# A change to a kernel

A Trainium2 kernel in Tile for eight cores. Each change is traced through the code before it is run; then its result is given, and at the end why.

## The inputs

From the reference program:

~~~python
kernel_name = 'mk_adaln_d2_jaxref_r8_6ee58f'
~~~

The reference program's inputs, by name, type and shape, before any split over the cores:

~~~text
L0_attn_x_bld: bfloat16 [32, 256, 128]
L0_attn_Wq: bfloat16 [128, 16, 64]
L0_attn_Wkv_down: bfloat16 [128, 32]
L0_attn_Wk_up: bfloat16 [32, 16, 64]
L0_attn_Wv_up: bfloat16 [32, 16, 64]
L0_attn_Wout: bfloat16 [16, 64, 128]
L0_ffn_sg_w: bfloat16 [256, 128]
L0_ffn_su_w: bfloat16 [256, 128]
L0_ffn_sd_w: bfloat16 [128, 256]
L0_ffn_router_w: bfloat16 [8, 128]
L0_ffn_routing_bias: bfloat16 [8]
L0_ffn_wg: bfloat16 [8, 256, 128]
L0_ffn_wu: bfloat16 [8, 256, 128]
L0_ffn_wd: bfloat16 [8, 128, 256]
L0_c: bfloat16 [32, 128]
L0_wmod: bfloat16 [128, 768]
L1_attn_W_z: bfloat16 [128, 128]
L1_attn_W_params: bfloat16 [96, 128]
L1_attn_conv_w: bfloat16 [128, 1, 4]
L1_attn_W_dt: bfloat16 [128, 64]
L1_attn_b_dt: bfloat16 [128]
L1_attn_A_log: bfloat16 [128, 16]
L1_attn_D: bfloat16 [128]
L1_attn_W_out: bfloat16 [128, 128]
L1_ffn_W_r: bfloat16 [128, 128]
L1_ffn_W_k: bfloat16 [128, 128]
L1_ffn_W_v: bfloat16 [128, 128]
L1_ffn_mu_r: bfloat16 [128]
L1_ffn_mu_k: bfloat16 [128]
L1_c: bfloat16 [32, 128]
L1_wmod: bfloat16 [128, 768]
~~~

## The kernel

This version passes the check below. Parts that the changes do not touch are left out, as marked.

~~~python
import numpy as np
import concourse.bass as bass
import concourse.tile as tile
from concourse import mybir
F32, F16, BF16 = mybir.dt.float32, mybir.dt.float16, mybir.dt.bfloat16
AF = mybir.ActivationFunctionType
ALU = mybir.AluOpType
AX = mybir.AxisListType
NB = 4
T = 256
NT = NB * T
ALL = [list(range(8))]
def input_shard_spec():
    b = ("core_a", "core_b", "hbm")
    return {
        "L0_attn_x_bld": (b, None, None),
        "L0_c": (b, None),
        "L1_c": (b, None),
    }
def kernel(tc, ins, outs):
    nc = tc.nc
    ins = {k: v[:] for k, v in ins.items()}
    out = outs[0][:]
    V, S, G, PE, SP = nc.vector, nc.scalar, nc.gpsimd, nc.tensor, nc.sync
    with tc.tile_pool(name="const", bufs=1) as cp, \
         tc.tile_pool(name="work", bufs=2) as wp, \
         tc.tile_pool(name="ps1", bufs=2, space=bass.MemoryType.PSUM) as p1, \
         tc.tile_pool(name="ps2", bufs=2, space=bass.MemoryType.PSUM) as p2, \
         tc.tile_pool(name="psa", bufs=2, space=bass.MemoryType.PSUM) as pa, \
         tc.tile_pool(name="dram", bufs=1, space=bass.MemoryType.DRAM) as dp:
        def ps1(dt=F32):
            return p1.tile([128, 512 if dt == F32 else 1024], dt, name="ps1", tag="ps1")
        def ps2(dt=F32):
            return p2.tile([128, 2, 512 if dt == F32 else 1024], dt, name="ps2", tag="ps2")
        def psa(dt=F32):
            return pa.tile([128, 512], dt, name="psa", tag="psa")
        def ct(shape, dt, name):
            return cp.tile(shape, dt, name=name)
        cT = ct([128, 8], BF16, "cT")
        xb = ct([128, 8, 128], BF16, "xb")
        xsrc = ins["L0_attn_x_bld"].rearrange("b (p t) d -> p b (t d)", t=2)
        xv = xb[:].rearrange("p (b t) d -> p b (t d)", t=2)
        with nc.allow_non_contiguous_dma(reason="tiny"):
            S.dma_start(out=cT[:, 0:4], in_=ins["L0_c"].rearrange("b d -> d b"))
            S.dma_start(out=cT[:, 4:8], in_=ins["L1_c"].rearrange("b d -> d b"))
        S.dma_start(out=xv[:, 0:2], in_=xsrc[:, 0:2])
# ... lines 47 to 49 left out
        G.dma_start(out=wmod[0][:], in_=ins["L0_wmod"])
        G.dma_start(out=wmod[1][:], in_=ins["L1_wmod"])
        wout = ct([128, 8, 128], BF16, "wout")
        G.dma_start(out=wout[:], in_=ins["L0_attn_Wout"].rearrange("(g two) k o -> (two k) g o", two=2))
        def tr(name, src, shape):
            t = ct(shape, BF16, name)
            SP.dma_start_transpose(out=t[:], in_=src)
            return t
# ... lines 58 to 62 left out
        rwT = ct([128, 8], BF16, "rwT")
        rbias = ct([128, 8], BF16, "rbias")
        cw = ct([128, 4], BF16, "cw")
        wdt = ct([128, 64], BF16, "wdt")
        vecs = ct([128, 4], BF16, "vecs")
# ... lines 68 to 88 left out
        wvvT = tr("wvvT", ins["L1_ffn_W_v"], [128, 128])
        idf = ct([128, 128], F32, "idf")
        V.memset(idf[:], 0.0)
        G.affine_select(out=idf[:], in_=idf[:], compare_op=ALU.not_equal, fill=1.0, base=0,
                        pattern=[[-1, 128]], channel_multiplier=1)
        idh = ct([128, 128], F16, "idh")
        V.memset(idh[:], 0.0)
        G.affine_select(out=idh[:], in_=idh[:], compare_op=ALU.not_equal, fill=1.0, base=0,
                        pattern=[[-1, 128]], channel_multiplier=1)
        ones32 = ct([128, 32], BF16, "ones32")
        V.memset(ones32[:], 1.0)
        mhalf = ct([128, 4], F32, "mhalf")
        V.memset(mhalf[:], -0.5)
        cf = ct([128, 8], F32, "cf")
        V.tensor_copy(out=cf[:], in_=cT[:])
        th = ct([128, 8], F32, "th")
        S.activation(out=th[:], in_=cf[:], func=AF.Exp, scale=-1.0)
        sc = ct([128, 8], F32, "sc")
        V.tensor_scalar_add(out=th[:], in0=th[:], scalar1=1.0)
        V.reciprocal(out=th[:], in_=th[:])
        V.tensor_tensor(out=sc[:], in0=cf[:], in1=th[:], op=ALU.mult)
        sc3 = ct([128, 2, 3, 4], BF16, "sc3")
# ... lines 111 to 122 left out
        V.reduce_sum(out=mod[:].rearrange("p l j b -> p (l j) b"), in_=pm[:, 0:144].rearrange("p (lj k b) -> p lj b k", k=3, b=4), axis=AX.X)
        modv = mod[:].rearrange("p l (h j) b -> p j (l h) b", j=3)
        V.tensor_scalar_add(out=modv[:, 1], in0=modv[:, 1], scalar1=1.0)
        sg = ct([128, 4, 4], F32, "sg")
        V.tensor_scalar(out=sg[:], in0=modv[:, 2], scalar1=0.0, scalar2=2.0, op0=ALU.is_ge, op1=ALU.mult)
        V.tensor_scalar_add(out=sg[:], in0=sg[:], scalar1=-1.0)
        V.tensor_tensor(out=modv[:, 2], in0=modv[:, 2], in1=sg[:], op=ALU.mult)
        V.tensor_scalar_max(out=modv[:, 2], in0=modv[:, 2], scalar1=0.25)
        V.tensor_tensor(out=modv[:, 2], in0=modv[:, 2], in1=sg[:], op=ALU.mult)
        gate = ct([128, 4, 4, 128], F32, "gate")
        gm = ct([128, 4, 4], F32, "gm")
        gscr = dp.tile([4, 4, 128], F32, name="gscr")
        V.tensor_copy(out=gm[:], in_=modv[:, 2])
        V.tensor_scalar_mul(out=gm[:, 3], in0=gm[:, 3], scalar1=0.5)
# ... lines 137 to 140 left out
        wqk = ct([128, 4, 128], F16, "wqk")
        pq = ps2()
# ... lines 143 to 147 left out
        S.mul(out=wqk[:].rearrange("p (a g) m -> p a (g m)", a=2), in_=pq[:, :, 0:256], mul=0.125)
        wkv4 = ct([128, 4, 32], BF16, "wkv4")
        V.tensor_copy(out=wkv4[:], in_=wkvd[:].unsqueeze(1).broadcast_to([128, 4, 32]))
        w2 = ct([128, 4, 128], F16, "w2")
        def make_w2():
            pw = ps2()
            for s_ in range(16):
                g, r = s_ // 4, s_ % 4
                o, j = 64 * (g // 2), (g % 2) * 4 + r
                PE.matmul(pw[32 * r:32 * r + 32, g // 2, (g % 2) * 128:(g % 2) * 128 + 128], lhsT=wvT[o:o + 64, j, :], rhs=wout[o:o + 64, j, :],
                          start=True, stop=True)
            S.copy(out=w2[:].rearrange("p (a g) m -> p a (g m)", a=2), in_=pw[:, :, 0:256])
# ... lines 160 to 162 left out
        def ln(gr, src, dt=F16, act=False, ps=ps1):
            mv = wp.tile([128, 4, 2], F32, name="mv", tag="mv")
            for t in range(4):
                st = wp.tile([128, 6], F32, name="st", tag="st", bufs=4)
                V.bn_stats(out=st[:], in_=src[:, 4 * gr + t, :])
                V.bn_aggr(out=mv[:, t, :], in_=st[:])
            rs = wp.tile([128, 4], F32, name="rs", tag="rs")
            if act:
                S.activation(out=rs[:], in_=mv[:, :, 1], func=AF.Ln, bias=epst[:, 0:1])
                S.activation(out=rs[:], in_=rs[:], func=AF.Exp, scale=-0.5)
            else:
                G.tensor_scalar(out=rs[:], in0=mv[:, :, 1], scalar1=1e-5, scalar2=None, op0=ALU.add)
                G.tensor_tensor(out=rs[:], in0=rs[:], in1=mhalf[:], op=ALU.pow)
            xn = wp.tile([128, 4, 128], dt, name="xn", tag="xn" + str(dt), bufs=1 if dt == F32 else 2)
            for t in range(4):
                V.tensor_scalar(out=xn[:, t, :], in0=src[:, 4 * gr + t, :], scalar1=mv[:, t, 0:1],
                                scalar2=rs[:, t:t + 1], op0=ALU.subtract, op1=ALU.mult)
            def trans():
                pt = ps(dt)
                for t in range(4):
                    PE.transpose(out=pt[:, t * 128:(t + 1) * 128], in_=xn[:, t, :],
                                 identity=(idf if dt == F32 else idh)[:])
                return pt[:, 0:512]
            return trans
        def nat(ap):
            return ap.rearrange("d (p t) -> d t p", t=2)
        def tp(ap):
            return ap.rearrange("d (t p) -> d t p", t=2)
        def resid(gr, gi, ps, src):
            tmp = wp.tile([128, 2, 2, 128], F32, name="tmp", tag="tmp", bufs=1)
            xs = x[:, 4 * gr:4 * gr + 4, :].rearrange("p (b t) d -> p b t d", t=2)
            V.tensor_tensor(out=tmp[:], in0=ps.rearrange("p (b t d) -> p b t d", b=2, t=2),
                            in1=gate[:, gi, 2 * gr:2 * gr + 2].unsqueeze(2).broadcast_to([128, 2, 2, 128]), op=ALU.mult)
            V.tensor_tensor(out=x[:, 4 * gr:4 * gr + 4, :], in0=src[:, 4 * gr:4 * gr + 4, :],
                            in1=tmp[:].rearrange("p b t d -> p (b t) d"), op=ALU.add)
        h1 = ct([128, NT], F16, "h1")
        qz = ct([128, 2, 8, 2, 256], BF16, "qz")
        qzv = qz[:].rearrange("p g r b d -> p (g r b d)").bitcast(F16).rearrange("p (k g c) -> p k g c", k=2, g=4)
        qT, zT = qzv[:, 0], qzv[:, 1]
        latT = ct([128, NT], F16, "latT")
        lat = ct([128, 8, 32], F16, "lat")
        def qk(gr):
            tr_ = ln(gr, xb, act=True)
            yield
            yield
            pt = tr_()
            yield
            for b in (2 * gr, 2 * gr + 1):
                c0 = b * T
                if gr:
                    V.tensor_scalar(out=nat(h1[:, c0:c0 + T]), in0=tp(pt[:, (b % 2) * T:(b % 2) * T + T]), scalar1=mod[:, 0, 1, b:b + 1],
                                    scalar2=mod[:, 0, 0, b:b + 1], op0=ALU.mult, op1=ALU.add)
                else:
                    S.activation(out=nat(h1[:, c0:c0 + T]), in_=tp(pt[:, (b % 2) * T:(b % 2) * T + T]), func=AF.Identity,
                                 scale=mod[:, 0, 1, b:b + 1], bias=mod[:, 0, 0, b:b + 1])
            yield
            c0 = gr * 512
            pl = ps1()
            PE.matmul(pl[:], lhsT=wkv4[:].rearrange("p a c -> p (a c)"), rhs=h1[:, c0:c0 + 512], start=True, stop=True)
            V.tensor_copy(out=latT[:, c0:c0 + 512], in_=pl[:])
            yield
            pl = ps1()
            for t in range(4):
                PE.matmul(pl[:, 32 * t:32 * t + 32], lhsT=h1[:, c0 + 128 * t:c0 + 128 * t + 128], rhs=wkvd[:],
                          start=True, stop=True)
            V.tensor_copy(out=lat[:, 4 * gr:4 * gr + 4, :].rearrange("p a c -> p (a c)"), in_=pl[:, 0:128])
            for g in range(4):
                yield
                pq = ps1()
                PE.matmul(pq[:], lhsT=wqk[:, g, :], rhs=h1[:, c0:c0 + 512], start=True, stop=True)
                V.tensor_copy(out=qT[:, g, c0:c0 + 512], in_=pq[:])
        po_of = {}
        marks = {}
        def attn_out(b):
            c0 = b * T
            gr = b // 2
            if b % 2 == 0:
                po_of[gr] = ps1()
            po = po_of[gr]
            for t in range(2):
                yield
                o = (b % 2) * 256 + t * 128
                for g in range(4):
                    PE.matmul(po[:, o:o + 128], lhsT=zT[:, g, c0 + t * 128:c0 + t * 128 + 128], rhs=w2[:, g, :],
                              start=(g == 0), stop=(g == 3))
            if b % 2:
                resid(gr, 0, po[:], xb)
        live = {}
        def attn_s(h):
            i, hh = h // 2, h % 2
            b, g = i // 4, i % 4
            c0 = b * T
            ps = ps2()
            for k in range(2):
                for j in range(2):
                    r = 32 * (hh * 2 + j)
                    if k == 0:
                        PE.matmul(ps[:, j, 0:256], lhsT=latT[r:r + 32, c0:c0 + 128], rhs=qT[r:r + 32, g, c0:c0 + T], start=True, stop=True)
                    else:
                        PE.matmul(ps[:, j, 256:384], lhsT=latT[r:r + 32, c0 + 128:c0 + 256], rhs=qT[r:r + 32, g, c0 + 128:c0 + T], start=True, stop=True)
            return ps
        def attn_e(h, ps):
            pp = wp.tile([128, 2, 512], BF16, name="pp", tag="pp", bufs=6)
            S.activation(out=pp[:, :, 0:384], in_=ps[:, :, 0:384], func=AF.Exp)
            dg = pp[:].rearrange("p j (k q) -> p j k q", q=256)[:, :, :, 0:128]
            marks["sel"] = G.affine_select(out=dg, in_=dg, compare_op=ALU.is_ge, fill=0.0, base=0,
                                           pattern=[[0, 2], [0, 2], [1, 128]], channel_multiplier=-1)
            live.setdefault(h // 2, []).append(pp)
        def attn_pv(i, k):
            b, g = i // 4, i % 4
            c0 = b * T
            if k == 0:
                live[i].append(psa())
            zd = live[i][2]
            for t in range(2):
                lh = lat[:, 2 * b + t, :] if k else ones32[:]
                for n in range(4):
                    r = 32 * n
                    src = live[i][n // 2][:, n % 2, 0:256] if t == 0 else live[i][n // 2][:, n % 2, 256:384]
                    PE.matmul(zd[r:r + 32, k * 256 + t * 128:k * 256 + 256], lhsT=lh, rhs=src, start=(t == 0), stop=(t == 1))
            if k == 0:
                rd = wp.tile([128, 256], F32, name="rd", tag="rd")
                live[i].append(rd)
                if i % 2:
                    V.reciprocal(out=rd[:], in_=zd[:, 0:256])
                else:
                    S.activation(out=rd[:], in_=zd[:, 0:256], func=AF.Ln)
                    S.activation(out=rd[:], in_=rd[:], func=AF.Exp, scale=-1.0)
            else:
                rd = live.pop(i)[3]
                marks["z"] = V.tensor_tensor(out=tp(zT[:, g, c0:c0 + T]), in0=nat(zd[:, 256:512]), in1=nat(rd[:]), op=ALU.mult)
        h2 = ct([128, NT], F16, "h2")
        wscr = dp.tile([2, 8, 512], F16, name="wscr")
        cscr = dp.tile([2, 16, 512], F16, name="cscr")
        cB = ct([128, 2, 16, 512], F16, "cB")
        rw32 = ct([128, 8], F32, "rw32")
        rb32 = ct([128, 8], F32, "rb32")
        NE = 9
        def router(gr):
            c0 = gr * 512
            tr_ = ln(gr, x, F32, act=(gr == 0))
            yield
            yield
            pt = tr_()
            yield
            h32 = wp.tile([128, 512], F32, name="h32", tag="h32", bufs=1)
            for b in (2 * gr, 2 * gr + 1):
                o = (b % 2) * T
                V.tensor_scalar(out=h32[:, o:o + T], in0=pt[:, o:o + T], scalar1=mod[:, 0, 4, b:b + 1], scalar2=mod[:, 0, 3, b:b + 1],
                                op0=ALU.mult, op1=ALU.add)
            G.tensor_copy(out=h2[:, c0:c0 + 512], in_=h32[:])
            yield
            pl = ps1()
            for t in range(4):
                PE.matmul(pl[:, t * 8:t * 8 + 8], lhsT=h32[:, t * 128:(t + 1) * 128], rhs=rw32[:], start=True, stop=True)
            yield
            lg = wp.tile([128, 4, 8], F32, name="lg", tag="lg")
            V.tensor_tensor(out=lg[:], in0=pl[:, 0:32].rearrange("p (t e) -> p t e", t=4),
                            in1=rb32[:].unsqueeze(1).broadcast_to([128, 4, 8]), op=ALU.add)
            pr = wp.tile([128, 4, 8], F32, name="pr", tag="pr")
            S.activation(out=pr[:], in_=lg[:], func=AF.Exp, scale=-1.0)
            m1 = wp.tile([128, 4], F32, name="m1", tag="m1")
            V.reduce_max(out=m1[:], in_=lg[:], axis=AX.X)
            l2 = wp.tile([128, 4, 8], F32, name="l2", tag="l2")
            fl = lambda a: a[:].rearrange("p a b -> p (a b)")
            bc = m1[:].unsqueeze(2).broadcast_to([128, 4, 8])
            V.tensor_tensor(out=l2[:], in0=lg[:], in1=bc, op=ALU.is_ge)
            V.scalar_tensor_tensor(out=fl(l2), in0=fl(l2), scalar=-1e30, in1=fl(lg), op0=ALU.mult, op1=ALU.add)
            V.reduce_max(out=m1[:], in_=l2[:], axis=AX.X)
            V.tensor_tensor(out=l2[:], in0=lg[:], in1=bc, op=ALU.is_ge)
            V.tensor_scalar_add(out=pr[:], in0=pr[:], scalar1=1.0)
            V.reciprocal(out=pr[:], in_=pr[:])
            V.tensor_tensor(out=pr[:], in0=pr[:], in1=l2[:], op=ALU.mult)
            V.reduce_sum(out=m1[:], in_=pr[:], axis=AX.X)
            V.reciprocal(out=m1[:], in_=m1[:])
            wt = wp.tile([128, 8, 4], F16, name="wt", tag="wt")
            V.tensor_tensor(out=wt[:].rearrange("p e t -> p t e"), in0=pr[:], in1=bc, op=ALU.mult)
            yield
            yield
            yield
            pw_ = ps1(F16)
            PE.transpose(out=pw_[0:32, 0:128], in_=wt[:].rearrange("p e t -> p (e t)"), identity=idh[:])
            wr = wp.tile([32, 128], F16, name="wr", tag="wr")
            V.tensor_copy(out=wr[:], in_=pw_[0:32, 0:128])
            SP.dma_start(out=wscr[gr].rearrange("e (t p) -> (e t) p", t=4), in_=wr[:])
            for q in range(4):
                SP.dma_start(out=cB[:, gr, 2 * q:2 * q + 2, :], in_=wscr[gr, 2 * q:2 * q + 2, :].partition_broadcast(128))
        def experts(gr):
            acc = psa()
            c0 = gr * 512
            hx = h2[:, c0:c0 + 512]
            W, sls, hes = {}, {}, {}
            def gate_up(e):
                if e == 0:
                    W[e] = sgT[:], suT[:], sdT[:], hx
                else:
                    o = (e - 1) * 256
                    xet = wp.tile([128, 512], F16, name="xe", tag="xe", bufs=3)
                    G.tensor_tensor(out=xet[:], in0=cB[:, gr, e - 1, :], in1=hx, op=ALU.mult)
                    W[e] = wgT[:, o:o + 256], wuT[:, o:o + 256], wdT[:, :, (e - 1) * 128:e * 128], xet[:]
                pg = ps2()
                sls[e] = wp.tile([128, 2, 512], F16, name="sl", tag="sl")
                for j in range(2):
                    PE.matmul(pg[:, j, :], lhsT=W[e][0][:, j * 128:(j + 1) * 128], rhs=hx, start=True, stop=True)
                marks["silu"] = S.activation(out=sls[e][:], in_=pg[:], func=AF.Silu)
            def up(e):
                hes[e] = wp.tile([128, 2, 512], F16, name="he", tag="he", bufs=3)
                for j in range(2):
                    pu = ps1()
                    marks["pe"] = PE.matmul(pu[:], lhsT=W[e][1][:, j * 128:(j + 1) * 128], rhs=W[e][3], start=True, stop=True)
                    marks["dve"] = V.tensor_tensor(out=hes[e][:, j, :], in0=pu[:], in1=sls[e][:, j, :], op=ALU.mult)
            def down(e):
                for t in range(4):
                    for j in range(2):
                        PE.matmul(acc[:, t * 128:(t + 1) * 128], lhsT=hes[e][:, j, t * 128:(t + 1) * 128], rhs=W[e][2][:, j, :],
                                  start=(e == 0 and t == 0 and j == 0), stop=(e == NE - 1 and j == 1), skip_group_check=True)
            gate_up(0)
            for e in range(NE):
                if e + 1 < NE:
                    gate_up(e + 1)
                up(e)
                if e:
                    down(e - 1)
                yield
            down(NE - 1)
            resid(gr, 1, acc[:], x)
        h3 = ct([128, NB, T + 3], F16, "h3")
        dcw = ct([128, 4, 128], F16, "dcw")
        wdtT = ct([64, 128], BF16, "wdtT")
        vf = ct([128, 4], F32, "vf")
        A = ct([128, 16], F32, "A")
        dgA = ct([128, 16, 128], BF16, "dgA")
        dgM = ct([128, 16, 128], BF16, "dgM")
        wrA = ct([128, 2, 128], F16, "wrA")
        wkA = ct([128, 2, 128], F16, "wkA")
        h4 = ct([128, NB, T + 1], F16, "h4")
        def ssm_consts():
            V.memset(h3[:, :, 0:3], 0.0)
            V.memset(h4[:, :, 0:1], 0.0)
            V.tensor_copy(out=rw32[:], in_=rwT[:])
            V.tensor_copy(out=rb32[:], in_=rbias[:])
            V.tensor_copy(out=vf[:], in_=vecs[:])
            idb = ct([128, 128], BF16, "idb")
            V.tensor_copy(out=idb[:], in_=idh[:])
            yield
            pt = ps1(BF16)
            PE.transpose(out=pt[0:64, 0:128], in_=wdt[:], identity=idb[:])
            V.tensor_copy(out=wdtT[:], in_=pt[0:64, 0:128])
            S.activation(out=A[:], in_=alog[:], func=AF.Exp)
            V.tensor_scalar_mul(out=A[:], in0=A[:], scalar1=-1.0)
            mk = ct([128, 16], F32, "mk")
            V.tensor_scalar(out=mk[:], in0=A[:], scalar1=-1e-5, scalar2=None, op0=ALU.is_gt)
            rA = ct([128, 16], F32, "rA")
            V.tensor_scalar_add(out=rA[:], in0=A[:], scalar1=1e-10)
            V.scalar_tensor_tensor(out=rA[:], in0=mk[:], scalar=-1.0, in1=rA[:], op0=ALU.mult, op1=ALU.add)
            V.reciprocal(out=rA[:], in_=rA[:])
            nm = ct([128, 16], F32, "nm")
            V.tensor_scalar(out=nm[:], in0=mk[:], scalar1=-1.0, scalar2=1.0, op0=ALU.mult, op1=ALU.add)
            V.tensor_tensor(out=rA[:], in0=rA[:], in1=nm[:], op=ALU.mult)
            omu = ct([128, 2], F32, "omu")
            V.tensor_scalar(out=omu[:], in0=vf[:, 2:4], scalar1=-1.0, scalar2=1.0, op0=ALU.mult, op1=ALU.add)
            yield
            bi = lambda n: idb[:].unsqueeze(1).broadcast_to([128, n, 128])
            bs = lambda v, n: v.unsqueeze(2).broadcast_to([128, n, 128])
            G.tensor_tensor(out=dcw[:], in0=bi(4), in1=bs(cw[:], 4), op=ALU.mult)
            yield
            for q in range(4):
                o = slice(4 * q, 4 * q + 4)
                G.tensor_tensor(out=dgA[:, o], in0=bi(4), in1=bs(rA[:, o], 4), op=ALU.mult)
                yield
                G.tensor_tensor(out=dgM[:, o], in0=bi(4), in1=bs(mk[:, o], 4), op=ALU.mult)
                yield
            for i, (wa, w) in enumerate(((wrA, wrT), (wkA, wkkT))):
                G.tensor_scalar(out=wa[:, 0, :], in0=w[:], scalar1=vf[:, 2 + i:3 + i], scalar2=0.0, op0=ALU.mult, op1=ALU.add)
                G.tensor_scalar(out=wa[:, 1, :], in0=w[:], scalar1=omu[:, i:i + 1], scalar2=0.0, op0=ALU.mult, op1=ALU.add)
                yield
        sz = ct([128, NT], F16, "sz")
        u = ct([128, NT], F16, "u")
        uS = ct([128, NB, T], F16, "uS")
        dtS = ct([128, NB, T], F32, "dtS")
        dtu = ct([128, NB, T], BF16, "dtu")
        ut = ct([64, NT], F16, "ut")
        cTs = ct([16, NT], F16, "cTs")
        def fl2(ap):
            return ap.rearrange("p b t -> p (b t)")
        def ssm_pre(gr, ps):
            c0 = gr * 512
            B = slice(2 * gr, 2 * gr + 2)
            tr_ = ln(gr, x, ps=ps)
            yield
            yield
            pt = tr_()
            yield
            for b in (2 * gr, 2 * gr + 1):
                o = (b % 2) * T
                S.activation(out=nat(h3[:, b, 3:]), in_=tp(pt[:, o:o + T]), func=AF.Identity, scale=mod[:, 1, 1, b:b + 1], bias=mod[:, 1, 0, b:b + 1])
            yield
            pc = ps()
            for k in range(4):
                PE.matmul(pc[:], lhsT=dcw[:, k, :], rhs=h3[:, B, k:k + T], start=(k == 0), stop=(k == 3))
            S.activation(out=u[:, c0:c0 + 512], in_=pc[:], func=AF.Silu)
            pp_ = ps()
            PE.matmul(pp_[0:64, :], lhsT=wpT[:, 0:64], rhs=h3[:, B, 3:], start=True, stop=True)
            V.tensor_copy(out=ut[:, c0:c0 + 512], in_=pp_[0:64, :])
            yield
            pz = ps()
            PE.matmul(pz[:], lhsT=wzT[:], rhs=h3[:, B, 3:], start=True, stop=True)
            S.activation(out=sz[:, c0:c0 + 512], in_=pz[:], func=AF.Silu)
            pd = ps()
            PE.matmul(pd[:], lhsT=wdtT[:], rhs=ut[:, c0:c0 + 512], start=True, stop=True)
            pdr = pd[:].rearrange("p (b t) -> p b t", b=2)
            S.activation(out=dtS[:, B, 1:], in_=pdr[:, :, 0:T - 1], func=AF.Softplus, bias=vf[:, 0:1])
            S.activation(out=dtS[:, B, 0:1], in_=pdr[:, :, 0:1], func=AF.Softplus, bias=vf[:, 0:1])
            u2 = u[:, c0:c0 + 512].rearrange("p (b t) -> p b t", b=2)
            V.tensor_copy(out=uS[:, B, 1:], in_=u2[:, :, 0:T - 1])
            V.tensor_copy(out=uS[:, B, 0:1], in_=u2[:, :, 0:1])
            G.tensor_tensor(out=dtu[:, B], in0=dtS[:, B], in1=uS[:, B], op=ALU.mult)
            yield
            pcT = ps()
            PE.matmul(pcT[0:16, :], lhsT=wpT[:, 80:96], rhs=h3[:, B, 3:], start=True, stop=True)
            V.tensor_copy(out=cTs[:, c0:c0 + 512], in_=pcT[0:16, :])
            SP.dma_start(out=cscr[gr], in_=cTs[:, c0:c0 + 512])
            for q in range(4):
                SP.dma_start(out=cB[:, gr, q * 4:q * 4 + 4, :], in_=cscr[gr, q * 4:q * 4 + 4, :].partition_broadcast(128))
            yield
        yg = ct([128, NT], F16, "yg")
        def ssm(gr):
            c0 = gr * 512
            B = slice(2 * gr, 2 * gr + 2)
# ... lines 492 to 494 left out
            def front(n):
                a = wp.tile([128, 2, T], F32, name="a", tag="a", bufs=4)
                S.activation(out=a[:], in_=dtS[:, B], func=AF.Exp, scale=A[:, n:n + 1])
                ee = wp.tile([128, 2, T], F16, name="ee", tag="ee", bufs=3)
                marks["act"] = S.activation(out=ee[:], in_=a[:], func=AF.Copy, bias=-1.0)
                fa = wp.tile([128, 2, T], F16, name="fa", tag="fa", bufs=3)
# ... lines 501 to 507 left out
            def back(n):
                a, pf = live2.pop(n)
                hs = wp.tile([128, 2, T], F16, name="hs", tag="hs", bufs=3)
# ... lines 511 to 513 left out
                hc = wp.tile([128, 2, T], F16, name="hc", tag="hc", bufs=3)
# ... lines 515 to 523 left out
            ysb = wp.tile([128, 512], F32, name="ysb", tag="ysb", bufs=1)
# ... lines 525 to 530 left out
        def tail(gr):
            c0 = gr * 512
            B = slice(2 * gr, 2 * gr + 2)
            po = ps1()
            for t in range(4):
                PE.matmul(po[:, t * 128:(t + 1) * 128], lhsT=yg[:, c0 + t * 128:c0 + t * 128 + 128], rhs=woT[:], start=True, stop=True)
            resid(gr, 2, po[:], x)
            yield
            tr_ = ln(gr, x)
            yield
            yield
            pt = tr_()
            yield
            for b in (2 * gr, 2 * gr + 1):
                o = (b % 2) * T
                S.activation(out=nat(h4[:, b, 1:]), in_=tp(pt[:, o:o + T]), func=AF.Identity, scale=mod[:, 1, 4, b:b + 1], bias=mod[:, 1, 3, b:b + 1])
            yield
            pk, pr_ = ps1(), ps1()
            for i in range(2):
                PE.matmul(pk[:], lhsT=wkA[:, i, :], rhs=h4[:, B, 1 - i:T + 1 - i], start=(i == 0), stop=(i == 1))
# ... lines 551 to 555 left out
            ka = wp.tile([128, 512], F16, name="ka", tag="ka", bufs=1)
            S.activation(out=ka[:], in_=pk[:], func=AF.Relu)
            k2 = wp.tile([128, 512], F16, name="k2", tag="k2", bufs=1)
# ... lines 559 to 561 left out
            tr_ = wp.tile([128, 512], F32, name="tr_", tag="tr_", bufs=1)
            S.activation(out=tr_[:], in_=pr_[:], func=AF.Tanh, scale=0.5)
            rg = wp.tile([128, 2, 2, 128], F32, name="rg", tag="rg", bufs=1)
# ... lines 565 to 577 left out
        def send(gr):
# ... lines 579 to 582 left out
            for b in range(2):
                SP.dma_start(out=out.rearrange("(r b) (p t) d -> b p r (t d)", b=NB, t=2)[2 * gr + b], in_=every[:, gr, :, b, :])
        def weave(main, filler=None, at=()):
            for i, _ in enumerate(main):
                if filler is not None and i in at:
                    next(filler, None)
            if filler is not None:
                for _ in filler:
                    pass
        def drain(g):
            for _ in g:
                pass
        ET = mybir.EngineType
        drain(qk(0))
        make_w2()
        fill = {h: [] for h in range(36)}
        def place(gen, hs):
            for h in hs:
                fill[h].append(gen)
        place(qk(1), range(1, 13))
        place(attn_out(0), range(10, 13))
        place(ssm_consts(), [12, 13, 14, 15, 16, 17, 18, 19, 20, 21, 22, 23, 24, 25])
        place(attn_out(1), range(18, 21))
        place(router(0), range(22, 34))
        place(attn_out(2), range(26, 29))
        with tc.manual_schedule(engines={ET.PE, ET.Activation}):
            pss = {0: attn_s(0), 1: attn_s(1)}
            for h in range(34):
                if h < 32:
                    attn_e(h, pss.pop(h))
                if h + 2 < 32:
                    pss[h + 2] = attn_s(h + 2)
                if h >= 2:
                    attn_pv(h // 2 - 1, h % 2)
                for gen in fill[h]:
                    next(gen, None)
            drain(attn_out(3))
        for gs in fill.values():
            for gen in gs:
                drain(gen)
        with tc.issue_after(marks["sel"].ins):
            for gr in range(2):
                G.memset(every[:, gr, 0, 0, 0:1], 0.0)
        ex0 = experts(0)
        rt1 = router(1)
        for i in range(12):
            next(rt1, None)
            if i in (3, 5, 7, 9, 11):
                next(ex0, None)
        drain(rt1)
        weave(ex0)
        weave(experts(1), ssm_pre(0, psa), at=(0, 1, 2, 3, 4, 5, 6))
        weave(ssm(0), ssm_pre(1, ps1), at=(0, 1, 2, 3, 4, 5, 6))
        weave(ssm(1), tail(0), at=(2, 3, 4, 5, 6, 8, 10))
        for _ in tail(1):
            pass
~~~

## The check

Each version is built for the chip and then run in the instruction-level simulator with its race detector on. The run must end, and the outputs must be finite and agree with the reference within bounds. A version can fail by a data race, a semaphore race, a deadlock, NaN or inf, wrong values, a read of memory that it has not written, or a refusal by the build. The simulator fills memory that was never written with NaN and refuses most reads of bytes that still belong to an earlier tile. Tile gives a tile its slot at its first write; tiles of one tag take their slots in the order in which the code first writes them, while other ready work may be reordered; a deadlock over slots is found when the kernel is built. The race detector takes semaphore waits and drains, with what follows from them, as order. Queue order serves between TensorE's matmuls and transposes, except in the row-tile case below; on another engine it does not order a compute instruction's write after an earlier compute instruction's read, whatever the distance. It also counts as data races, when nothing orders them, two engines on one PSUM bank and 32-partition quadrant, reads included; two matmuls from different row tiles of one tiling mode into one bank and quadrant; and two Pool instructions in which different Q7 cores both read or both write the same 16 partitions, the cores being counted from each operand's start partition. A wait on an engine's compute instruction covers its earlier compute instructions. Most reads of SBUF or PSUM bytes last written under another tensor's name are refused, padding included.

## Change 1, to the kernel above

~~~diff
--- before.py
+++ after.py
@@ -1,4 +1,4 @@
-import numpy as np
+import math
 import concourse.bass as bass
 import concourse.tile as tile
 from concourse import mybir
@@ -10,6 +10,7 @@
 T = 256
 NT = NB * T
 ALL = [list(range(8))]
+LIMIT = 75.0
 def input_shard_spec():
     b = ("core_a", "core_b", "hbm")
     return {
@@ -28,8 +29,13 @@
          tc.tile_pool(name="ps2", bufs=2, space=bass.MemoryType.PSUM) as p2, \
          tc.tile_pool(name="psa", bufs=2, space=bass.MemoryType.PSUM) as pa, \
          tc.tile_pool(name="dram", bufs=1, space=bass.MemoryType.DRAM) as dp:
+        p1state = {"n": 0, "only": None}
         def ps1(dt=F32):
-            return p1.tile([128, 512 if dt == F32 else 1024], dt, name="ps1", tag="ps1")
+            p1state["n"] += 1
+            tag = p1state["only"] or "AB" + str(p1state["n"] % 2)
+            return p1.tile([128, 512 if dt == F32 else 1024], dt, name="ps1", tag=tag, bufs=1)
+        def psden():
+            return p1.tile([128, 512], F32, name="psden", tag="AB1", bufs=1)
         def ps2(dt=F32):
             return p2.tile([128, 2, 512 if dt == F32 else 1024], dt, name="ps2", tag="ps2")
         def psa(dt=F32):
@@ -95,8 +101,25 @@
         V.memset(idh[:], 0.0)
         G.affine_select(out=idh[:], in_=idh[:], compare_op=ALU.not_equal, fill=1.0, base=0,
                         pattern=[[-1, 128]], channel_multiplier=1)
-        ones32 = ct([128, 32], BF16, "ones32")
-        V.memset(ones32[:], 1.0)
+        oh = ct([128, 4, 32], BF16, "oh")
+        V.memset(oh[:], 0.0)
+        V.memset(oh[:, 0, 8:32], 1.0)
+        for g in range(4):
+            V.memset(oh[:, g, g:g + 5:4], 1.0)
+        sel = ct([128, 4, 4, 32], BF16, "sel")
+        G.memset(sel[:], 0.0)
+        for o in (0, -4):
+            G.affine_select(out=sel[:], in_=sel[:], compare_op=ALU.not_equal, fill=1.0, base=o,
+                            pattern=[[-1, 4], [-32, 4], [0, 32]], channel_multiplier=1)
+        nlo = ct([128, 1], F32, "nlo")
+        nlo16 = ct([128, 4, 4], F32, "nlo16")
+        G.memset(nlo16[:], 0.0)
+        G.affine_select(out=nlo16[:], in_=nlo16[:], compare_op=ALU.not_equal, fill=1.0, base=0,
+                        pattern=[[-1, 4], [-32, 4]], channel_multiplier=1)
+        V.reduce_sum(out=nlo[:], in_=nlo16[:].rearrange("p a b -> p (a b)"), axis=AX.X)
+        V.tensor_scalar_add(out=nlo[:], in0=nlo[:], scalar1=-1.0)
+        ebase = ct([128, 8], F32, "ebase")
+        V.memset(ebase[:], math.e)
         mhalf = ct([128, 4], F32, "mhalf")
         V.memset(mhalf[:], -0.5)
         cf = ct([128, 8], F32, "cf")
@@ -204,7 +227,6 @@
         def qk(gr):
             tr_ = ln(gr, xb, act=True)
             yield
-            yield
             pt = tr_()
             yield
             for b in (2 * gr, 2 * gr + 1):
@@ -221,33 +243,39 @@
             PE.matmul(pl[:], lhsT=wkv4[:].rearrange("p a c -> p (a c)"), rhs=h1[:, c0:c0 + 512], start=True, stop=True)
             V.tensor_copy(out=latT[:, c0:c0 + 512], in_=pl[:])
             yield
+            pq = ps1()
+            PE.matmul(pq[:], lhsT=wqk[:, 0, :], rhs=h1[:, c0:c0 + 512], start=True, stop=True)
+            V.tensor_copy(out=qT[:, 0, c0:c0 + 512], in_=pq[:])
+            yield
             pl = ps1()
             for t in range(4):
                 PE.matmul(pl[:, 32 * t:32 * t + 32], lhsT=h1[:, c0 + 128 * t:c0 + 128 * t + 128], rhs=wkvd[:],
                           start=True, stop=True)
             V.tensor_copy(out=lat[:, 4 * gr:4 * gr + 4, :].rearrange("p a c -> p (a c)"), in_=pl[:, 0:128])
-            for g in range(4):
-                yield
+            yield
+            for g in range(1, 4):
                 pq = ps1()
                 PE.matmul(pq[:], lhsT=wqk[:, g, :], rhs=h1[:, c0:c0 + 512], start=True, stop=True)
                 V.tensor_copy(out=qT[:, g, c0:c0 + 512], in_=pq[:])
-        po_of = {}
+                yield
+            bound(gr)
+            yield
         marks = {}
         def attn_out(b):
             c0 = b * T
-            gr = b // 2
-            if b % 2 == 0:
-                po_of[gr] = ps1()
-            po = po_of[gr]
+            po = ps1()
             for t in range(2):
-                yield
-                o = (b % 2) * 256 + t * 128
                 for g in range(4):
-                    PE.matmul(po[:, o:o + 128], lhsT=zT[:, g, c0 + t * 128:c0 + t * 128 + 128], rhs=w2[:, g, :],
+                    PE.matmul(po[:, t * 128:t * 128 + 128], lhsT=zT[:, g, c0 + t * 128:c0 + t * 128 + 128], rhs=w2[:, g, :],
                               start=(g == 0), stop=(g == 3))
-            if b % 2:
-                resid(gr, 0, po[:], xb)
-        live = {}
+                if t == 0:
+                    yield
+            tmp = wp.tile([128, 2, 128], F32, name="tmpa", tag="tmp", bufs=1)
+            V.tensor_tensor(out=tmp[:], in0=po[:, 0:256].rearrange("p (t d) -> p t d", t=2),
+                            in1=gate[:, 0, b:b + 1].broadcast_to([128, 2, 128]), op=ALU.mult)
+            V.tensor_tensor(out=x[:, 2 * b:2 * b + 2, :], in0=xb[:, 2 * b:2 * b + 2, :], in1=tmp[:], op=ALU.add)
+            yield
+        live, zds, zus, dens = {}, {}, {}, {}
         def attn_s(h):
             i, hh = h // 2, h % 2
             b, g = i // 4, i % 4
@@ -270,33 +298,120 @@
             live.setdefault(h // 2, []).append(pp)
         def attn_pv(i, k):
             b, g = i // 4, i % 4
+            if k == 0:
+                if g == 0:
+                    dens[b] = psden()
+                ps, o = dens[b], 0
+            else:
+                if g % 2 == 0:
+                    zds[b] = psa()
+                ps, o = zds[b], (g % 2) * 256
+            for t in range(2):
+                for r in range(4):
+                    lh = lat[:, 2 * b + t, :] if k else oh[:, g, :]
+                    src = live[i][r // 2][:, r % 2, 0:256] if t == 0 else live[i][r // 2][:, r % 2, 256:384]
+                    if k:
+                        PE.matmul(ps[32 * r:32 * r + 32, o + t * 128:o + 256], lhsT=lh, rhs=src, start=(t == 0), stop=(t == 1))
+                    else:
+                        PE.matmul(ps[32 * r:32 * r + 32, t * 128:256], lhsT=lh, rhs=src, start=(g == 0 and t == 0), stop=(g == 3 and t == 1),
+                                  skip_group_check=True)
+            if k and g % 2:
+                zu = wp.tile([128, 2, 256], F32, name="zu", tag="zu", bufs=3)
+                V.tensor_copy(out=zu[:].rearrange("p a q -> p (a q)"), in_=ps[:])
+                zus[b, g // 2] = zu
+            if k:
+                live.pop(i)
+        def norm(b):
             c0 = b * T
-            if k == 0:
-                live[i].append(psa())
-            zd = live[i][2]
+            rd = wp.tile([128, 256], F32, name="rd", tag="rd", bufs=1)
+            S.activation(out=rd[:], in_=dens[b][:, 0:256], func=AF.Ln)
+            marks["rd"] = S.activation(out=rd[:], in_=rd[:], func=AF.Exp, scale=-1.0)
+            rh = wp.tile([128, 2, 256], BF16, name="rh", tag="rh", bufs=1)
+            V.tensor_copy(out=rh[:, 0], in_=rd[:])
+            V.scalar_tensor_tensor(out=rh[:, 1], in0=rh[:, 0], scalar=nlo[:, 0:1], in1=rd[:], op0=ALU.mult, op1=ALU.add)
+            yield
+            yield
+            yield
+            for a in range(2):
+                pr = ps1()
+                for g in range(2):
+                    PE.matmul(pr[:, g * 256:g * 256 + 256], lhsT=sel[:, 2 * a + g].rearrange("p r d -> p (r d)"), rhs=rh[:, 1], start=True, stop=True)
+                v = lambda ap: ap.rearrange("p g (q t) -> p g t q", t=2)
+                marks["z"] = V.tensor_tensor(out=zT[:, 2 * a:2 * a + 2, c0:c0 + T].rearrange("p g (t q) -> p g t q", t=2),
+                                             in0=v(zus[b, a][:]), in1=v(pr[:].rearrange("p (g q) -> p g q", g=2)), op=ALU.mult)
+                yield
+        blk = ct([128, 4], F32, "blk")
+        V.memset(blk[:], 1.0)
+        G.affine_select(out=blk[:], in_=blk[:], compare_op=ALU.is_ge, fill=0.0, base=0, pattern=[[-32, 4]], channel_multiplier=1)
+        G.affine_select(out=blk[:], in_=blk[:], compare_op=ALU.is_ge, fill=0.0, base=31, pattern=[[32, 4]], channel_multiplier=-1)
+        aq = ct([128, 2, 4, 2], F32, "aq")
+        l2m = ct([128, 8], F32, "l2m")
+        flag = ct([1, 1], mybir.dt.int32, "flag")
+        def bound(gr):
+            c0 = gr * 512
+            V.tensor_reduce(out=aq[:, gr], in_=qT[:, :, c0:c0 + 512].rearrange("p g (b t) -> p g b t", b=2), op=ALU.max, axis=AX.X,
+                            apply_absolute_value=True)
+            sq = wp.tile([128, 4, 32], F32, name="sq", tag="sq", bufs=1)
+            lt = lat[:, 4 * gr:4 * gr + 4, :]
+            V.tensor_tensor(out=sq[:], in0=lt, in1=lt, op=ALU.mult)
+            V.reduce_sum(out=l2m[:, 4 * gr:4 * gr + 4], in_=sq[:], axis=AX.X)
+        def bound_flag():
+            aqf = aq[:].rearrange("p a g b -> p (a g b)")
+            V.tensor_tensor(out=aqf, in0=aqf, in1=aqf, op=ALU.mult)
+            lm = ct([128, 1], F32, "lm")
+            V.reduce_max(out=lm[:], in_=l2m[:], axis=AX.X)
+            pb = ps1()
+            PE.matmul(pb[0:4, 0:16], lhsT=blk[:], rhs=aqf, start=True, stop=True)
+            qm = ct([4, 1], F32, "qm")
+            V.reduce_max(out=qm[:], in_=pb[0:4, 0:16], axis=AX.X)
+            pb = ps1()
+            PE.matmul(pb[0:1, 0:128], lhsT=lm[:], rhs=idf[:], start=True, stop=True)
+            PE.matmul(pb[0:1, 128:132], lhsT=qm[:], rhs=idf[0:4, 0:4], start=True, stop=True)
+            b2 = ct([1, 2], F32, "b2")
+            V.reduce_max(out=b2[:, 0:1], in_=pb[0:1, 0:128], axis=AX.X)
+            V.reduce_max(out=b2[:, 1:2], in_=pb[0:1, 128:132], axis=AX.X)
+            V.tensor_tensor(out=b2[:, 0:1], in0=b2[:, 0:1], in1=b2[:, 1:2], op=ALU.mult)
+            V.tensor_scalar(out=flag[:], in0=b2[:, 0:1], scalar1=LIMIT * LIMIT, scalar2=None, op0=ALU.is_le)
+        def slow_attn(b, g):
+            c0 = b * T
+            z = psa()
             for t in range(2):
-                lh = lat[:, 2 * b + t, :] if k else ones32[:]
-                for n in range(4):
-                    r = 32 * n
-                    src = live[i][n // 2][:, n % 2, 0:256] if t == 0 else live[i][n // 2][:, n % 2, 256:384]
-                    PE.matmul(zd[r:r + 32, k * 256 + t * 128:k * 256 + 256], lhsT=lh, rhs=src, start=(t == 0), stop=(t == 1))
-            if k == 0:
-                rd = wp.tile([128, 256], F32, name="rd", tag="rd")
-                live[i].append(rd)
-                if i % 2:
-                    V.reciprocal(out=rd[:], in_=zd[:, 0:256])
-                else:
-                    S.activation(out=rd[:], in_=zd[:, 0:256], func=AF.Ln)
-                    S.activation(out=rd[:], in_=rd[:], func=AF.Exp, scale=-1.0)
-            else:
-                rd = live.pop(i)[3]
-                marks["z"] = V.tensor_tensor(out=tp(zT[:, g, c0:c0 + T]), in0=nat(zd[:, 256:512]), in1=nat(rd[:]), op=ALU.mult)
+                n = 128 * (t + 1)
+                sb = wp.tile([128, 4, 256], F32, name="sb", tag="sb", bufs=1)
+                for a in range(2):
+                    ps = ps2()
+                    for j in range(2):
+                        r = 32 * (2 * a + j)
+                        PE.matmul(ps[:, j, 0:n], lhsT=qT[r:r + 32, g, c0 + 128 * t:c0 + 128 * t + 128], rhs=latT[r:r + 32, c0:c0 + n], start=True, stop=True)
+                    V.tensor_copy(out=sb[:, 2 * a:2 * a + 2, 0:n], in_=ps[:, :, 0:n])
+                dg = sb[:, :, 128 * t:128 * t + 128]
+                G.affine_select(out=dg, in_=dg, compare_op=ALU.is_ge, fill=-3e38, base=0, pattern=[[0, 4], [-1, 128]], channel_multiplier=1)
+                mx = wp.tile([128, 4], F32, name="mx", tag="mx", bufs=1)
+                V.reduce_max(out=mx[:], in_=sb[:, :, 0:n], axis=AX.X)
+                V.tensor_tensor(out=sb[:, :, 0:n], in0=sb[:, :, 0:n], in1=mx[:].unsqueeze(2).broadcast_to([128, 4, n]), op=ALU.subtract)
+                S.activation(out=sb[:, :, 0:n], in_=sb[:, :, 0:n], func=AF.Exp)
+                V.reduce_sum(out=mx[:], in_=sb[:, :, 0:n], axis=AX.X)
+                V.reciprocal(out=mx[:], in_=mx[:])
+                p16 = wp.tile([128, 4, 256], F16, name="p16", tag="sl")
+                V.tensor_tensor(out=p16[:, :, 0:n], in0=sb[:, :, 0:n], in1=mx[:].unsqueeze(2).broadcast_to([128, 4, n]), op=ALU.mult)
+                for k in range(t + 1):
+                    pt = ps1(F16)
+                    for r in range(4):
+                        PE.transpose(out=pt[:, r * 128:r * 128 + 128], in_=p16[:, r, k * 128:k * 128 + 128], identity=idh[:])
+                    pT = wp.tile([128, 512], F16, name="pT", tag="xe", bufs=3)
+                    V.tensor_copy(out=pT[:], in_=pt[:, 0:512])
+                    for r in range(4):
+                        PE.matmul(z[32 * r:32 * r + 32, 128 * t:128 * t + 128], lhsT=lat[:, 2 * b + k, :], rhs=pT[:, r * 128:r * 128 + 128],
+                                  start=(k == 0), stop=(k == t))
+            V.tensor_copy(out=tp(zT[:, g, c0:c0 + T]), in_=nat(z[:, 0:256]))
         h2 = ct([128, NT], F16, "h2")
         wscr = dp.tile([2, 8, 512], F16, name="wscr")
         cscr = dp.tile([2, 16, 512], F16, name="cscr")
         cB = ct([128, 2, 16, 512], F16, "cB")
         rw32 = ct([128, 8], F32, "rw32")
         rb32 = ct([128, 8], F32, "rb32")
+        V.tensor_copy(out=rw32[:], in_=rwT[:])
+        V.tensor_copy(out=rb32[:], in_=rbias[:])
         NE = 9
         def router(gr):
             c0 = gr * 512
@@ -310,7 +425,7 @@
                 o = (b % 2) * T
                 V.tensor_scalar(out=h32[:, o:o + T], in0=pt[:, o:o + T], scalar1=mod[:, 0, 4, b:b + 1], scalar2=mod[:, 0, 3, b:b + 1],
                                 op0=ALU.mult, op1=ALU.add)
-            G.tensor_copy(out=h2[:, c0:c0 + 512], in_=h32[:])
+            V.tensor_copy(out=h2[:, c0:c0 + 512], in_=h32[:])
             yield
             pl = ps1()
             for t in range(4):
@@ -319,24 +434,33 @@
             lg = wp.tile([128, 4, 8], F32, name="lg", tag="lg")
             V.tensor_tensor(out=lg[:], in0=pl[:, 0:32].rearrange("p (t e) -> p t e", t=4),
                             in1=rb32[:].unsqueeze(1).broadcast_to([128, 4, 8]), op=ALU.add)
-            pr = wp.tile([128, 4, 8], F32, name="pr", tag="pr")
-            S.activation(out=pr[:], in_=lg[:], func=AF.Exp, scale=-1.0)
-            m1 = wp.tile([128, 4], F32, name="m1", tag="m1")
-            V.reduce_max(out=m1[:], in_=lg[:], axis=AX.X)
+            m12 = wp.tile([128, 2, 4], F32, name="m12", tag="m12")
+            V.reduce_max(out=m12[:, 0], in_=lg[:], axis=AX.X)
+            ge1 = wp.tile([128, 4, 8], F32, name="ge1", tag="ge1")
             l2 = wp.tile([128, 4, 8], F32, name="l2", tag="l2")
             fl = lambda a: a[:].rearrange("p a b -> p (a b)")
-            bc = m1[:].unsqueeze(2).broadcast_to([128, 4, 8])
-            V.tensor_tensor(out=l2[:], in0=lg[:], in1=bc, op=ALU.is_ge)
-            V.scalar_tensor_tensor(out=fl(l2), in0=fl(l2), scalar=-1e30, in1=fl(lg), op0=ALU.mult, op1=ALU.add)
-            V.reduce_max(out=m1[:], in_=l2[:], axis=AX.X)
-            V.tensor_tensor(out=l2[:], in0=lg[:], in1=bc, op=ALU.is_ge)
-            V.tensor_scalar_add(out=pr[:], in0=pr[:], scalar1=1.0)
-            V.reciprocal(out=pr[:], in_=pr[:])
-            V.tensor_tensor(out=pr[:], in0=pr[:], in1=l2[:], op=ALU.mult)
-            V.reduce_sum(out=m1[:], in_=pr[:], axis=AX.X)
-            V.reciprocal(out=m1[:], in_=m1[:])
+            bc = lambda v: v.unsqueeze(2).broadcast_to([128, 4, 8])
+            V.tensor_tensor(out=ge1[:], in0=lg[:], in1=bc(m12[:, 0]), op=ALU.is_ge)
+            V.scalar_tensor_tensor(out=fl(l2), in0=fl(ge1), scalar=-1e30, in1=fl(lg), op0=ALU.mult, op1=ALU.add)
+            V.reduce_max(out=m12[:, 1], in_=l2[:], axis=AX.X)
+            V.tensor_tensor(out=l2[:], in0=l2[:], in1=bc(m12[:, 1]), op=ALU.is_ge)
+            m12f = m12[:].rearrange("p a b -> p (a b)")
+            V.tensor_scalar_mul(out=m12f, in0=m12f, scalar1=-1.0)
+            if gr == 0:
+                S.activation(out=m12f, in_=m12f, func=AF.Exp)
+            else:
+                G.tensor_tensor(out=m12f, in0=ebase[:], in1=m12f, op=ALU.pow)
+            V.tensor_scalar_add(out=m12f, in0=m12f, scalar1=1.0)
+            V.reciprocal(out=m12f, in_=m12f)
+            sm = wp.tile([128, 4], F32, name="sm", tag="sm")
+            V.tensor_tensor(out=sm[:], in0=m12[:, 0], in1=m12[:, 1], op=ALU.add)
+            V.reciprocal(out=sm[:], in_=sm[:])
+            V.tensor_tensor(out=m12[:], in0=m12[:], in1=sm[:].unsqueeze(1).broadcast_to([128, 2, 4]), op=ALU.mult)
+            V.tensor_tensor(out=ge1[:], in0=ge1[:], in1=bc(m12[:, 0]), op=ALU.mult)
+            V.tensor_tensor(out=l2[:], in0=l2[:], in1=bc(m12[:, 1]), op=ALU.mult)
             wt = wp.tile([128, 8, 4], F16, name="wt", tag="wt")
-            V.tensor_tensor(out=wt[:].rearrange("p e t -> p t e"), in0=pr[:], in1=bc, op=ALU.mult)
+            V.tensor_tensor(out=wt[:].rearrange("p e t -> p t e"), in0=ge1[:], in1=l2[:], op=ALU.add)
+            yield
             yield
             yield
             yield
@@ -347,6 +471,7 @@
             SP.dma_start(out=wscr[gr].rearrange("e (t p) -> (e t) p", t=4), in_=wr[:])
             for q in range(4):
                 SP.dma_start(out=cB[:, gr, 2 * q:2 * q + 2, :], in_=wscr[gr, 2 * q:2 * q + 2, :].partition_broadcast(128))
+            yield
         def experts(gr):
             acc = psa()
             c0 = gr * 512
@@ -399,15 +524,14 @@
         def ssm_consts():
             V.memset(h3[:, :, 0:3], 0.0)
             V.memset(h4[:, :, 0:1], 0.0)
-            V.tensor_copy(out=rw32[:], in_=rwT[:])
-            V.tensor_copy(out=rb32[:], in_=rbias[:])
-            V.tensor_copy(out=vf[:], in_=vecs[:])
             idb = ct([128, 128], BF16, "idb")
             V.tensor_copy(out=idb[:], in_=idh[:])
             yield
             pt = ps1(BF16)
             PE.transpose(out=pt[0:64, 0:128], in_=wdt[:], identity=idb[:])
             V.tensor_copy(out=wdtT[:], in_=pt[0:64, 0:128])
+            yield
+            V.tensor_copy(out=vf[:], in_=vecs[:])
             S.activation(out=A[:], in_=alog[:], func=AF.Exp)
             V.tensor_scalar_mul(out=A[:], in0=A[:], scalar1=-1.0)
             mk = ct([128, 16], F32, "mk")
@@ -421,7 +545,6 @@
             V.tensor_tensor(out=rA[:], in0=rA[:], in1=nm[:], op=ALU.mult)
             omu = ct([128, 2], F32, "omu")
             V.tensor_scalar(out=omu[:], in0=vf[:, 2:4], scalar1=-1.0, scalar2=1.0, op0=ALU.mult, op1=ALU.add)
-            yield
             bi = lambda n: idb[:].unsqueeze(1).broadcast_to([128, n, 128])
             bs = lambda v, n: v.unsqueeze(2).broadcast_to([128, n, 128])
             G.tensor_tensor(out=dcw[:], in0=bi(4), in1=bs(cw[:], 4), op=ALU.mult)
@@ -429,13 +552,11 @@
             for q in range(4):
                 o = slice(4 * q, 4 * q + 4)
                 G.tensor_tensor(out=dgA[:, o], in0=bi(4), in1=bs(rA[:, o], 4), op=ALU.mult)
-                yield
                 G.tensor_tensor(out=dgM[:, o], in0=bi(4), in1=bs(mk[:, o], 4), op=ALU.mult)
                 yield
             for i, (wa, w) in enumerate(((wrA, wrT), (wkA, wkkT))):
                 G.tensor_scalar(out=wa[:, 0, :], in0=w[:], scalar1=vf[:, 2 + i:3 + i], scalar2=0.0, op0=ALU.mult, op1=ALU.add)
                 G.tensor_scalar(out=wa[:, 1, :], in0=w[:], scalar1=omu[:, i:i + 1], scalar2=0.0, op0=ALU.mult, op1=ALU.add)
-                yield
         sz = ct([128, NT], F16, "sz")
         u = ct([128, NT], F16, "u")
         uS = ct([128, NB, T], F16, "uS")
@@ -450,9 +571,7 @@
             B = slice(2 * gr, 2 * gr + 2)
             tr_ = ln(gr, x, ps=ps)
             yield
-            yield
             pt = tr_()
-            yield
             for b in (2 * gr, 2 * gr + 1):
                 o = (b % 2) * T
                 S.activation(out=nat(h3[:, b, 3:]), in_=tp(pt[:, o:o + T]), func=AF.Identity, scale=mod[:, 1, 1, b:b + 1], bias=mod[:, 1, 0, b:b + 1])
@@ -538,9 +657,7 @@
             yield
             tr_ = ln(gr, x)
             yield
-            yield
             pt = tr_()
-            yield
             for b in (2 * gr, 2 * gr + 1):
                 o = (b % 2) * T
                 S.activation(out=nat(h4[:, b, 1:]), in_=tp(pt[:, o:o + T]), func=AF.Identity, scale=mod[:, 1, 4, b:b + 1], bias=mod[:, 1, 3, b:b + 1])
@@ -593,46 +710,61 @@
             for _ in g:
                 pass
         ET = mybir.EngineType
+        p1state["only"] = "AB0"
         drain(qk(0))
         make_w2()
-        fill = {h: [] for h in range(36)}
+        fill = {h: [] for h in range(40)}
         def place(gen, hs):
             for h in hs:
                 fill[h].append(gen)
-        place(qk(1), range(1, 13))
-        place(attn_out(0), range(10, 13))
-        place(ssm_consts(), [12, 13, 14, 15, 16, 17, 18, 19, 20, 21, 22, 23, 24, 25])
-        place(attn_out(1), range(18, 21))
-        place(router(0), range(22, 34))
-        place(attn_out(2), range(26, 29))
-        with tc.manual_schedule(engines={ET.PE, ET.Activation}):
+        def bflag():
+            bound_flag()
+            yield
+        norms = [norm(b) for b in range(NB)]
+        outs_ = [attn_out(b) for b in range(NB)]
+        rt0 = router(0)
+        place(qk(1), range(1, 12))
+        for b in range(3):
+            place(norms[b], range(8 * b + 10, 8 * b + 15))
+            place(outs_[b], range(8 * b + 15, 8 * b + 18))
+        place(bflag(), [19])
+        place(rt0, range(26, 34))
+        with tc.manual_schedule(engines={ET.PE}):
             pss = {0: attn_s(0), 1: attn_s(1)}
             for h in range(34):
                 if h < 32:
                     attn_e(h, pss.pop(h))
-                if h + 2 < 32:
-                    pss[h + 2] = attn_s(h + 2)
                 if h >= 2:
                     attn_pv(h // 2 - 1, h % 2)
                 for gen in fill[h]:
                     next(gen, None)
-            drain(attn_out(3))
-        for gs in fill.values():
-            for gen in gs:
-                drain(gen)
+                if h + 2 < 32:
+                    pss[h + 2] = attn_s(h + 2)
+            drain(norms[3])
+        fr = nc.values_load(flag[0:1, 0:1], min_val=0, max_val=1)
+        with tc.If(fr == 0):
+            for b in range(NB):
+                for g in range(4):
+                    slow_attn(b, g)
+            for b in range(3):
+                drain(attn_out(b))
+            drain(router(0))
+        p1state["only"] = None
+        drain(outs_[3])
         with tc.issue_after(marks["sel"].ins):
             for gr in range(2):
                 G.memset(every[:, gr, 0, 0, 0:1], 0.0)
+        sc_ = ssm_consts()
+        rt1 = router(1)
         ex0 = experts(0)
-        rt1 = router(1)
         for i in range(12):
             next(rt1, None)
-            if i in (3, 5, 7, 9, 11):
+            if i % 2:
                 next(ex0, None)
         drain(rt1)
-        weave(ex0)
-        weave(experts(1), ssm_pre(0, psa), at=(0, 1, 2, 3, 4, 5, 6))
-        weave(ssm(0), ssm_pre(1, ps1), at=(0, 1, 2, 3, 4, 5, 6))
-        weave(ssm(1), tail(0), at=(2, 3, 4, 5, 6, 8, 10))
+        weave(ex0, sc_, at=(0, 1, 2, 3, 4, 5, 6, 7, 8))
+        weave(experts(1), ssm_pre(0, psa), at=(1, 2, 3, 4, 5))
+        weave(ssm(0), ssm_pre(1, ps1), at=(1, 2, 3, 4, 5))
+        weave(ssm(1), tail(0), at=(2, 4, 6, 8, 10))
         for _ in tail(1):
             pass
~~~

### Trace

1. Hunks in order.
- Imports: `math` replaces `np`; `LIMIT = 75.0` is new.
- `ps1`: tags "AB0"/"AB1", bufs=1 each, or only `p1state["only"]`; `psden` takes "AB1".
- Constants: `oh`, `sel`, `nlo`, `nlo16`, `ebase` replace `ones32`.
- `qk`: one yield fewer after `ln`, query group 0 earlier, `bound(gr)` at the end.
- `attn_out`: one `ps1` per batch, x written per batch, tag "tmp".
- `attn_pv`/`norm`: four groups' denominators in one `psden` bank, numerators copied to `zu` (bufs=3), reciprocal spread by `sel`.
- `bound`, `bound_flag`, `slow_attn`: new; `flag` is int32 [1,1].
- `router`: `rw32`, `rb32` copied earlier, new weight arithmetic, one more yield after `wt`, one at the end.
- `ssm_consts`, `ssm_pre`, `tail`: yields moved; `vf` copied later.
- Main: manual schedule for PE only, new placements, a `tc.If`, and the loop draining every `fill` generator removed.

2. PSUM space. AB0 and AB1 take one bank each, ps2 takes 2 x 2 banks, psa takes 2. That makes 8 banks of 2 KiB, exactly what the Trainium skill's PSUM page gives per partition. The SBUF total cannot be formed from the printed lines.

3. Do the denominators accumulate correctly? For g=0, t=0 `start` is true and the write covers columns 0:256 of quadrant r. At t=1 it adds into 128:256, and for g=1 to 3 `start` stays false. The zero region is bank x quadrant, so quadrant r's start does not clear another quadrant. `oh[:, g, g:g + 5:4]` puts group g's sum on rows 32r+g and 32r+g+4. `oh[:, 0, 8:32]` makes the other rows positive, so Ln sees no zero.

4. Do `nlo` and `sel` match? `nlo` is 0 on rows 32r+g with g<4 and -1 elsewhere. `rh[:, 1]` is therefore rd rounded to bf16 on those rows, and rd minus its bf16 rounding on rows 32r+g+4. The two `affine_select` passes put ones at p=g+32r and p=g+32r+4, so the matmul adds high and low parts. The widths agree: 128 contraction rows, 128 output rows, 256 columns.

5. Could AB1 stall? For batch b the last denominator matmul comes at h=8b+8, and `norm(b)` begins at h=8b+10. At h=8b+10 `attn_pv` runs before the fill and first writes the next `psden`, which waits for `norm(b)`'s Ln. That Ln needs only earlier PE work, and ScalarE is no longer under the manual order. No cycle arises.

6. Could AB0 stall? PE keeps code order, so the danger is a tile still owed PE writes when the next tile is first written.
- `qk(1)` has 10 steps, h=1 to 10, alone on AB0.
- `norm(0)` uses AB0 at 13 and 14, `attn_out(0)` at 15 and 16.
- `bflag` is whole at 19; `norm(1)` uses 21 and 22.
- `norm(2)` uses 29 and 30. Router 0's `pt` is filled at 28 and read by VectorE code at 29, after `norm(2)`'s turn; that read needs no later PE work.
- `attn_out(2)` opens `po` at 31 and finishes at 32. Router 0's `pl` was filled at 30, its reader `lg` needs only that, and router 0 opens no tile at 31 or 32.
No circular wait is found.

7. `zu` has three slots: written at h=8b+5 and 8b+9, read at 8b+13 and 8b+14. The write at 8b+13 is the third live tile and the one at 8b+17 follows a read. This closes.

8. `bound_flag`: `blk` has one column per 32 partitions, so `pb[0:4, 0:16]` holds sums per head quadrant. The two small matmuls write disjoint columns 0:128 and 128:132 of one row; the second's start clears bits, not data. VectorE reads one PSUM input at a time. The `flag` write is to SBUF. No fault here.

9. Who finishes router 0? Its pieces after the change:
- piece 1 `ln`; 2 empty; 3 `pt = tr_()`; 4 `h32` and `h2`; 5 `pl` matmuls;
- 6 `lg` through `wt`, up to the added yield;
- 7, 8 and 9 empty, because four yields now stand between `wt` and `pw_ = ps1(F16)`;
- 10 holds `pw_`, `wr`, the DMA to `wscr` and the four DMAs into `cB`.
`place(rt0, range(26, 34))` gives eight calls: h=26 is piece 1, h=30 piece 5, h=31 piece 6, h=33 piece 8.

10. Is it resumed elsewhere? The old loop `for gs in fill.values():` with `drain(gen)` would have done it, but it is removed. After the loop come `drain(norms[3])`, the `tc.If`, `drain(outs_[3])`, then `rt1`, `ex0` and `sc_`. No later line names `rt0`. The `drain(router(0))` under `with tc.If(fr == 0):` is a fresh generator and executes only when the bound fails. So pieces 9 and 10 of `rt0` are never emitted on the fast path.

11. Consequence. `experts(0)`, at `gate_up(1)`, executes `G.tensor_tensor(out=xet[:], in0=cB[:, gr, e - 1, :], in1=hx, op=ALU.mult)` on `cB[:, 0, 0, :]`. The other printed writers of `cB[:, 0]` are the slow branch and `ssm_pre(0)`, woven into `experts(1)`, after `experts(0)` in code. With flag=1 those bytes hold the fill NaN, and `xet` would carry it into `up(1)`. `h2` for gr 0 is written in piece 4, so `hx` is sound.

12. Which path is taken? `flag` is 1 when the product of squared maxima is at most 75². The passing kernel exponentiates scores without subtracting a maximum, which points to modest scores. The exact bound cannot be formed without the inputs; a slow-path run would write `cB` and hide the omission.

13. Remaining places. `rw32` and `rb32` are written before router 0. `vf` is copied before its uses in `ssm_consts`, which `weave(ex0, sc_, ...)` drains before `ssm_pre(0)`. `router(1)` is fully drained, so `cB[:, 1]` is written. The unprinted lines of `ssm` and `tail` decide nothing here.

14. Weighing. The reordering and slot accesses close. The fault is the unfinished `rt0`: on the fast path group 0's routing weights never reach `cB`, and the first routed expert of group 0 reads never-written SBUF. NaN further on would be the same fault seen later. The forecast is a read of unwritten memory; the remaining doubt is the branch taken.

Verdict before the run: it reads memory that it has not written, or goes out of bounds (chance of passing: 8 in 100).

### Result

The version read memory that it had not written, or went out of bounds.

~~~text
concourse.bass_interp.WorkerFailure: Worker process crashed during simulation: 1 (exit code 1), 2 (exit code 1), 3 (exit code 1), 4 (exit code 1), 5 (exit code 1), 6 (exit code 1), 7 (exit code 1), 8 (exit code 1)
Worker 1 raised RuntimeError: Attempt to read data for sbuf tensor cB_293 (id: 63) accessed memory that's uninitialized
(The other workers' errors are in this exception's `raised`, and on stderr.)
~~~

## Trying a fix

Steps 9 to 11 found it: tensor `cB_293` is `cB`, and the uninitialized read is the one step 11 names in `gate_up(1)`. The repair must run pieces 9 and 10 of `rt0` before the `tc.If`, so that the slow branch can still overwrite their result.

~~~diff
--- before.py
+++ after.py
@@ -742,4 +742,5 @@
                     pss[h + 2] = attn_s(h + 2)
             drain(norms[3])
+            drain(rt0)
         fr = nc.values_load(flag[0:1, 0:1], min_val=0, max_val=1)
         with tc.If(fr == 0):
~~~

Pieces 9 and 10 now emit the transpose, `wr`, one DMA into `wscr[0]` and four into `cB[:, 0]` on either path. One more AB0 tile follows the two of `norms[3]`, whose readers need no later TensorE work, so no slot cycle appears; `wr` has two buffers and no space is added. The other generators are complete. What remains is a second fault hidden by the early crash, in `experts`, the unprinted lines of `ssm`, or the untaken branch. Chance of passing: 85 in 100.

The patched version passed the check.

The run confirms the cause and the forecast: with `drain(rt0)` after `drain(norms[3])` the version passes, in the simulator only and not on a chip. The patch cures the fault, since it emits the missing transpose, copy and DMAs before the `If`. It adds no wait of its own and takes back no line of the change. The slow branch that the forecast left open is built, but the run does not show it executed.

## Why change 1 failed

The rule is in the stated check: a version can fail by a read of memory that it has not written. A generator's code after a `yield` is issued only when something resumes it again. In the original kernel `place(router(0), range(22, 34))` gave 12 calls for eight yields, and the loop over `fill.values()` with `drain(gen)` would have finished anything left.

A chip would be harmed too. By the code the group-0 weights never reach `cB` on the fast path, so the experts would multiply by whatever `cB` held (not run).

The trace in hindsight. The forecast was right. Steps 9 and 10 decided it, and their count holds: eight calls, with the `cB` writes in the tenth piece.

Step 11's path of a NaN through `xet` into `up(1)` was never reached, because the simulator stopped at the read of `cB`.

Step 12's doubt about the branch is settled for the core quoted: the read found nothing written, so the slow arm had not covered the omission. Until then the branch rested on a guess about modest scores.

Steps 5 to 7, on slots, agree with the patched version's build and passing run, in the simulator only. No deciding step rested on left-out lines.

To carry over. When a change adds yields to a generator, gives it fewer calls, or removes the loop that drained every generator, count the resumptions left for each generator object against its yields, and check that every piece that writes a buffer read later is still issued on the branch taken.
